# A change to a kernel

A Trainium2 kernel in Tile for eight cores. Each change is traced through the code before it is run; then its result is given, and at the end why.

## The inputs

From the reference program:

~~~python
kernel_name = 'mk_hybrid_d1_jaxref_r8_ecb210'
~~~

The reference program's inputs, by name, type and shape, before any split over the cores:

~~~text
L0_attn_a_x: bfloat16 [4, 1024, 128]
L0_attn_a_Wk: bfloat16 [128, 128]
L0_attn_a_Wq: bfloat16 [128, 128]
L0_attn_a_Wv: bfloat16 [128, 128]
L0_attn_a_Wo: bfloat16 [128, 128]
L0_attn_a_bo: bfloat16 [128]
L0_attn_a_kln_w: bfloat16 [8]
L0_attn_a_kln_b: bfloat16 [8]
L0_attn_a_qln_w: bfloat16 [8]
L0_attn_a_qln_b: bfloat16 [8]
L0_attn_b_ternary_factor_u: bfloat16 [1024, 128]
L0_attn_b_ternary_factor_v: bfloat16 [1024, 128]
L0_ffn_ln1_g: bfloat16 [128]
L0_ffn_ln1_b: bfloat16 [128]
L0_ffn_attn_w: bfloat16 [128, 128]
L0_ffn_ln2_g: bfloat16 [128]
L0_ffn_ln2_b: bfloat16 [128]
L0_ffn_gate_w: bfloat16 [8, 128]
L0_ffn_gate_proj: bfloat16 [8, 512, 128]
L0_ffn_up_proj: bfloat16 [8, 512, 128]
L0_ffn_down_proj: bfloat16 [8, 128, 512]
~~~

## The kernel

This version passes the check below. Parts that the changes do not touch are left out, as marked.

~~~python
from functools import partial as F_
from itertools import chain
import ml_dtypes
import numpy as np
import concourse.tile as tile
from concourse import bass, mybir
from concourse.kernels.custom_comms.operand import DstId, remote_transfer
from concourse.libnrt import (
    PhysicalAddress,
    get_dma_mask_from_physical,
    logical_to_physical_core_id,
)
F32 = mybir.dt.float32
BF = mybir.dt.bfloat16
HF = mybir.dt.float16
AF = mybir.ActivationFunctionType
ALU = mybir.AluOpType
AX = mybir.AxisListType
ET = mybir.EngineType
EPS = 1e-5
GROUPS = [list(range(8))]
SAFE = 75.0
def input_shard_spec():
    return {
        "L0_attn_a_x": (("core_a", "core_b"), None, None),
        "L0_attn_b_ternary_factor_u": ("hbm", None),
        "L0_attn_b_ternary_factor_v": ("hbm", None),
    }
# ... lines 29 to 37 left out
    kk = np.arange(128)[:, None, None]
# ... lines 39 to 46 left out
def kernel(tc, ins, outs):
    nc = tc.nc
    out = outs[0][:]
    W = {k[3:]: v[:] for k, v in ins.items()}
# ... lines 51 to 54 left out
    V, S, G, PE = nc.vector, nc.scalar, nc.gpsimd, nc.tensor
    from contextlib import ExitStack
    with ExitStack() as st:
        con = st.enter_context(tc.tile_pool(name="con", bufs=1))
        psF = st.enter_context(tc.tile_pool(name="psF", bufs=2, space=bass.MemoryType.PSUM))
        psV = st.enter_context(tc.tile_pool(name="psV", bufs=4, space=bass.MemoryType.PSUM))
        sm = st.enter_context(tc.tile_pool(name="sm", bufs=2))
        pd = st.enter_context(tc.tile_pool(name="pd", bufs=2, space=bass.MemoryType.DRAM))
        pstk = ExitStack()
        pf1 = pstk.enter_context(tc.tile_pool(name="pf", bufs=2))
        rst = ExitStack()
        raw = rst.enter_context(tc.tile_pool(name="raw", bufs=1))
        def vps(shape, dt=F32, nm="v"):
            return psV.tile(shape, dt, name=nm, tag="v")
        def fps(nm="f"):
            return psF.tile([128, 2, 512], F32, name=nm, tag="f")
        S.preload_act_table_set("natural_log_exp_and_others")
        xall = raw.tile([128, 8, 128], BF, name="xall")
        nc.sync.dma_start(out=xall[:, 0:4], in_=x[0, 0:512].rearrange("(n p) e -> p n e", p=128))
        nc.scalar.dma_start(out=xall[:, 4:8], in_=x[0, 512:1024].rearrange("(n p) e -> p n e", p=128))
        epst = con.tile([128, 1], F32, name="epst")
        mhalf = con.tile([128, 16], F32, name="mhalf")
        V.memset(epst[:], EPS)
        V.memset(mhalf[:], -0.5)
        LD = nc.sync.dma_start
        ident = con.tile([128, 128], BF, name="ident")
        LD(out=ident[:], in_=nc.inline_tensor(cst["ident"], name="c_ident")[:])
        identh = con.tile([128, 128], HF, name="identh")
        V.tensor_copy(out=identh[:], in_=ident[:])
        wqk = raw.tile([128, 2, 128], BF, name="wqk")
        LD(out=wqk[:, 1], in_=W["attn_a_Wk"])
        LD(out=wqk[:, 0], in_=W["attn_a_Wq"])
        hblk = raw.tile([128, 128], BF, name="hblk")
        LD(out=hblk[:], in_=nc.inline_tensor(cst["hblk"], name="c_hblk")[:])
        wv = raw.tile([128, 128], BF, name="wv")
        LD(out=wv[:], in_=W["attn_a_Wv"])
        hmask = raw.tile([128, 24], BF, name="hmask")
        LD(out=hmask[:], in_=nc.inline_tensor(cst["hmask"], name="c_hmask")[:])
        prm = raw.tile([128, 4, 8], BF, name="prm")
        for i, nm in enumerate(("qln_w", "qln_b", "kln_w", "kln_b")):
            LD(out=prm[:, i], in_=W["attn_a_" + nm].unsqueeze(0).broadcast_to([128, 8]))
        qkp = raw.tile([128, 4], F32, name="qkp")
        causal2 = raw.tile([128, 2, 64], BF, name="causal2")
        LD(out=causal2[:], in_=nc.inline_tensor(cst["causal"], name="c_causal")[:].rearrange("o p f -> p o f"))
        causal = raw.tile([128, 2, 32], BF, name="causal")
        V.tensor_copy(
            out=causal[:].rearrange("p b q -> p (b q)"),
            in_=causal2[:, bass.ds(par, 1)].rearrange("p o f -> p (o f)"),
        )
        aw = raw.tile([128, 128], BF, name="aw")
        LD(out=aw[:], in_=W["ffn_attn_w"])
        gw = raw.tile([8, 128], BF, name="gw")
        LD(out=gw[:], in_=W["ffn_gate_w"])
        wgn = raw.tile([128, 32, 128], BF, name="wgn")
        wun = raw.tile([128, 32, 128], BF, name="wun")
        wdn = raw.tile([128, 8, 512], BF, name="wdn")
        lnp = con.tile([128, 4], BF, name="lnp")
        wo = raw.tile([128, 128], BF, name="wo")
        bo = raw.tile([128, 128], BF, name="bo")
        id32t = con.tile([128, 128], F32, name="id32t")
        xq = raw.tile([128, 2, 2, 128], BF, name="xq")
        xqv = x[0].rearrange("(m q p b) e -> p q m b e", m=2, q=128, p=2, b=2)
        for hf in range(2):
# ... lines 118 to 122 left out
            if hf == 0:
# ... lines 124 to 128 left out
                LD(
                    out=xq[:].rearrange("q m b e -> q m (b e)"),
                    in_=xqv[bass.ds(par, 1)].rearrange("o q m b e -> (o q) m (b e)"),
                )
        fu, fv = W["attn_b_ternary_factor_u"], W["attn_b_ternary_factor_v"]
        fun = con.tile([128, 4, 128], BF, name="fun")
        fvn = con.tile([128, 4, 128], BF, name="fvn")
        LD(out=fun[:], in_=fu.rearrange("(n p) e -> p n e", p=128))
        LD(out=fvn[:], in_=fv.rearrange("(n p) e -> p n e", p=128))
        lnp32 = con.tile([128, 4], F32, name="lnp32")
        xo = con.tile([128, 2, 2, 256], HF, name="xo")
        xr = [con.tile([128, 256], HF, name=f"xr{m}") for m in range(2)]
        gr = [con.tile([128, 256], HF, name=f"gr{m}") for m in range(2)]
        gs = [con.tile([128, 256], HF, name=f"gs{m}") for m in range(2)]
        orv = [con.tile([128, 8, 256], BF, name=f"orv{m}") for m in range(2)]
        omine = [con.tile([128, 256], BF, name=f"omine{m}") for m in range(2)]
        wgT = con.tile([128, 32, 128], HF, name="wgT")
        wuT = con.tile([128, 32, 128], HF, name="wuT")
        wdT = con.tile([128, 32, 128], HF, name="wdT")
        awT = con.tile([128, 128], HF, name="awT")
        gwT = con.tile([128, 8], F32, name="gwT")
        fuT = con.tile([128, 4, 128], HF, name="fuT")
        fvT = con.tile([128, 4, 128], HF, name="fvT")
        def prep_small():
            tp = vps([128, 1024], BF)
            PE.transpose(tp[:, 0:128], aw[:], ident[:])
            PE.transpose(tp[:, 128:136], gw[:], ident[0:8, 0:8])
            V.tensor_copy(out=awT[:], in_=tp[:, 0:128])
            V.tensor_copy(out=gwT[:], in_=tp[:, 128:136])
            V.tensor_copy(out=lnp32[:], in_=lnp[:])
            yield
        def prep_weights(lo, hi):
            wdnv = wdn[:].rearrange("h e (c i) -> h (e c) i", c=4)
            for o in range(lo, hi):
                for src, dst in ((wgn, wgT), (wun, wuT), (wdnv, wdT)):
                    tp = vps([128, 8, 128], BF)
                    for i in range(8):
                        PE.transpose(tp[:, i], src[:, 8 * o + i], ident[:])
                        if i == 3:
                            yield
                    V.tensor_copy(out=dst[:, 8 * o : 8 * o + 8], in_=tp[:])
                    yield
        def prep_b():
            tp = vps([128, 8, 128], BF)
            for i in range(4):
                PE.transpose(tp[:, i], fun[:, i], ident[:])
                PE.transpose(tp[:, 4 + i], fvn[:, i], ident[:])
                if i == 1:
                    yield
            V.tensor_copy(out=fuT[:], in_=tp[:, 0:4])
            V.tensor_copy(out=fvT[:], in_=tp[:, 4:8])
            yield
        def bn(xt, nb, nm):
            s6 = sm.tile([128, nb, 6], F32, name="s6" + nm)
            mv = sm.tile([128, nb, 2], F32, name="mv" + nm)
            for i in range(nb):
                V.bn_stats(out=s6[:, i], in_=xt[:, i])
            for i in range(nb):
                V.bn_aggr(out=mv[:, i], in_=s6[:, i])
            return mv
        x1 = con.tile([128, 4, 128], F32, name="x1")
        x2 = con.tile([128, 4, 128], F32, name="x2")
        A = {}
        SC = float(1.0 / np.sqrt(8.0))
        def attn_setup(pa):
            wm = sm.tile([128, 32], F32, name="wm")
            V.tensor_reduce(
                out=wm[:], in_=wqk[:].rearrange("p a (h s) -> p (a h) s", s=8), axis=AX.X, op=ALU.add
            )
            A["wqkc"] = pa.tile([128, 2, 128], HF, name="wqkc")
            V.scalar_tensor_tensor(
                out=A["wqkc"][:].rearrange("p a (h s) -> p (a h) s", s=8),
                in0=wm[:].unsqueeze(2).broadcast_to([128, 32, 8]), scalar=-0.125,
                in1=wqk[:].rearrange("p a (h s) -> p (a h) s", s=8), op0=ALU.mult, op1=ALU.add,
            )
            pm = sm.tile([128, 4, 8], F32, name="pm")
            V.tensor_tensor(
                out=pm[:], in0=prm[:], in1=hmask[:, 16:24].unsqueeze(1).broadcast_to([128, 4, 8]), op=ALU.mult
            )
            V.tensor_reduce(out=qkp[:], in_=pm[:], axis=AX.X, op=ALU.add)
            A["wqm"] = sm.tile([128, 2, 16], F32, name="wqm")
            for a in range(2):
                V.tensor_tensor(
                    out=A["wqm"][:, a], in0=hmask[:, 0:16], in1=qkp[:, a : a + 1].broadcast_to([128, 16]), op=ALU.mult
                )
            A["kT"] = pa.tile([128, 1024], HF, name="kT")
            A["qm"] = pa.tile([128, 16, 2, 256], HF, name="qm")
            A["va"] = pa.tile([128, 8, 16, 9], BF, name="va")
            V.memset(A["va"][:, :, :, 8:9], 1.0)
            A["xb"] = pa.tile([128, 4, 128], F32, name="xb")
        def guard(pa):
            s2 = sm.tile([128, 4, 8], F32, name="g_s2")
            V.tensor_tensor(out=s2[:], in0=prm[:], in1=prm[:], op=ALU.mult)
            t = sm.tile([128, 4], F32, name="g_t")
            V.tensor_reduce(out=t[:, 0:2], in_=s2[:, 0:4:2], axis=AX.X, op=ALU.max)
            V.tensor_reduce(out=t[:, 2:4], in_=s2[:, 1:4:2], axis=AX.X, op=ALU.add)
            V.scalar_tensor_tensor(
                out=t[:, 0:2], in0=t[:, 0:2], scalar=8.0, in1=t[:, 2:4], op0=ALU.mult, op1=ALU.add
            )
            V.tensor_tensor(out=t[:, 2:3], in0=t[:, 0:1], in1=t[:, 1:2], op=ALU.mult)
            V.tensor_scalar(out=t[:, 3:4], in0=t[:, 2:3], scalar1=SAFE * SAFE * 2.0, scalar2=None, op0=ALU.is_le)
            A["flag"] = pa.tile([128, 1], mybir.dt.int32, name="flag")
            V.tensor_scalar(out=A["flag"][:], in0=t[:, 3:4], scalar1=0.0, scalar2=None, op0=ALU.is_equal)
            A["os"] = pa.tile([128, 4, 128], HF, name="os")
            G.memset(A["os"][:], 0.0)
        def attn_true_max(pa):
            kT, qm, va = A["kT"], A["qm"], A["va"]
            mk = pa.tile([128, 2, 512], BF, name="mk_n")
            nc.sync.dma_start(
                out=mk[:].rearrange("p b k -> p (b k)"),
                in_=nc.inline_tensor(cst["cneg"], name="c_cneg")[:][bass.ds(par, 1)].rearrange("o p f -> p (o f)"),
            )
            ss = pa.tile([128, 1024], F32, name="ss")
            Ps = pa.tile([128, 1024], BF, name="Ps")
            PT = pa.tile([128, 8, 128], BF, name="PT")
            mx = pa.tile([128, 2], F32, name="mx")
            for m in range(2):
                nk = 512 * (m + 1)
                for b in range(2):
                    with tc.For_i(0, 16) as h:
                        sp = [vps([128, 512], F32, "sp") for _ in range(m + 1)]
                        for a in range(m + 1):
                            PE.matmul(
                                sp[a][:], lhsT=qm[:, bass.ds(h, 1), m, 128 * b : 128 * b + 128].rearrange("p o q -> p (o q)"),
                                rhs=kT[:, 512 * a : 512 * a + 512], start=True, stop=True,
                            )
                        V.tensor_tensor(out=ss[:, 512 * m : nk], in0=sp[m][:], in1=mk[:, b], op=ALU.add)
                        if m:
                            V.tensor_copy(out=ss[:, 0:512], in_=sp[0][:])
                        V.tensor_reduce(out=mx[:, 0:1], in_=ss[:, 0:nk], axis=AX.X, op=ALU.max)
                        V.tensor_scalar(out=mx[:, 0:1], in0=mx[:, 0:1], scalar1=-SC, scalar2=None, op0=ALU.mult)
                        S.activation(Ps[:, 0:nk], ss[:, 0:nk], AF.Exp, scale=SC, bias=mx[:, 0:1])
                        tp = vps([128, 8, 128], BF)
                        for kb in range(nk // 128):
                            PE.transpose(tp[:, kb], Ps[:, 128 * kb : 128 * kb + 128], ident[:])
                        V.tensor_copy(out=PT[:, 0 : nk // 128], in_=tp[:, 0 : nk // 128])
                        av = vps([128, 9])
                        for kb in range(nk // 128):
                            PE.matmul(
                                av[:], lhsT=PT[:, kb], rhs=va[:, kb, bass.ds(h, 1)].rearrange("p o s -> p (o s)"),
                                start=(kb == 0), stop=(kb == nk // 128 - 1),
                            )
                        V.reciprocal(out=mx[:, 1:2], in_=av[:, 8:9])
                        V.tensor_scalar(
                            out=A["os"][:, 2 * m + b, bass.ds(h * 8, 8)], in0=av[:, 0:8], scalar1=mx[:, 1:2], scalar2=None, op0=ALU.mult
                        )
            V.memset(A["wqm"][:], 0.0)
        def attn_pro(pa, m):
            xm = xall[:, 4 * m : 4 * m + 4]
            mv = bn(xm, 4, "0")
            rs = sm.tile([128, 4], F32, name="rs0")
            S.activation(rs[:], mv[:, :, 1], AF.Ln, bias=epst[:])
            S.activation(rs[:], rs[:], AF.Exp, scale=-0.5)
            if m == 0:
                attn_setup(pa)
            yield
            xn = pa.tile([128, 4, 128], HF, name=f"xn{m}")
            tp = vps([128, 4, 128], HF)
            for i in range(4):
                V.tensor_scalar(
                    out=xn[:, i], in0=xm[:, i], scalar1=mv[:, i, 0:1], scalar2=rs[:, i : i + 1],
                    op0=ALU.subtract, op1=ALU.mult,
                )
                PE.transpose(tp[:, i], xn[:, i], identh[:])
            xnT = pa.tile([128, 512], HF, name=f"xnT{m}")
            V.tensor_copy(out=xnT[:], in_=tp[:].rearrange("p n e -> p (n e)"))
            yield
            kq = fps("kq")
            kqf = kq[:].rearrange("p a b -> p (a b)")[:, 0:768]
            PE.matmul(kq[:, 0], lhsT=A["wqkc"][:, 1], rhs=xnT[:], start=True, stop=True)
            PE.matmul(
                kq[:, 1, 0:256].rearrange("e (b q) -> e b q", b=2), lhsT=A["wqkc"][:, 0],
                rhs=xnT[:].rearrange("e (q p b) -> e p b q", q=128, p=2, b=2)[:, bass.ds(par, 1)].rearrange(
                    "e o b q -> e (o b) q"
                ),
                start=True, stop=True,
            )
            sq = pa.tile([128, 768], HF, name=f"sq{m}")
            S.activation(sq[:], kqf, AF.Square, scale=0.25)
            yield
            lv = pa.tile([128, 768], F32, name=f"lv{m}")
            for lo, hi in ((0, 512), (512, 768)):
                vp = vps([128, hi - lo], F32, "vp")
                PE.matmul(vp[:], lhsT=hblk[:], rhs=sq[:, lo:hi], start=True, stop=True)
                S.activation(lv[:, lo:hi], vp[:], AF.Ln, bias=epst[:])
            S.activation(lv[:], lv[:], AF.Exp, scale=-0.5)
            yield
            A["fin", m] = (kqf, lv, xnT)
            yield
        def attn_fin(pa, m):
            kqf, lv, xnT = A["fin", m]
            z = pa.tile([128, 768], HF, name=f"z{m}")
            V.tensor_tensor(out=z[:], in0=kqf, in1=lv[:], op=ALU.mult)
            V.tensor_scalar(
                out=A["kT"][:, 512 * m : 512 * m + 512], in0=z[:, 0:512], scalar1=qkp[:, 2:3], scalar2=qkp[:, 3:4],
                op0=ALU.mult, op1=ALU.add,
            )
            for j in range(16):
                (G if j >= 10 else V).tensor_scalar(
                    out=A["qm"][:, j, m], in0=z[:, 512:768], scalar1=A["wqm"][:, 0, j : j + 1],
                    scalar2=A["wqm"][:, 1, j : j + 1], op0=ALU.mult, op1=ALU.add,
                )
            vv = vps([128, 4, 128])
            for i in range(4):
                PE.matmul(vv[:, i], lhsT=xnT[:, 128 * i : 128 * i + 128], rhs=wv[:], start=True, stop=True)
            V.tensor_copy(
                out=A["va"][:, 4 * m : 4 * m + 4, :, 0:8], in_=vv[:].rearrange("p n (h s) -> p n h s", s=8)
            )
        def resid():
            for m in range(2):
                G.tensor_tensor(
                    out=A["xb"][:, 2 * m : 2 * m + 2], in0=xq[:, m],
                    in1=bo[:].unsqueeze(1).broadcast_to([128, 2, 128]), op=ALU.add,
                )
            yield
        def attn_scores(pp, fill):
            kT, qm, va = A["kT"], A["qm"], A["va"]
            avs = []
            todo = []
            started = set()
            def do_av(m, kb, Pv, c):
                av = A["av", m]
                for h in range(4 * c, 4 * c + 4):
                    for b in range(2):
                        PE.matmul(
                            av[:, b, h, 0:9], lhsT=Pv[:, h, b], rhs=va[:, kb, h], start=m not in started,
                            stop=(kb == 4 * m + 3), skip_group_check=True,
                        )
                        started.add(m)
            slot = 0
            for m in range(2):
                A["av", m] = vps([128, 2, 16, 16], F32, "av")
                for kb in range(4 * m + 4):
                    kd = kb - 4 * m
                    qlo = 32 * kd if kd > 0 else 0
                    n = 128 - qlo
                    P = pp.tile([128, 32, 128], BF, name="P")
                    if qlo:
                        G.memzero(P[:, :, 0:qlo])
                    nh = 4 if kd <= 1 else 8
                    for hp in range(16 // nh):
                        sc = fps("sc")
                        w = nh * n
                        for a in range(2):
                            for hh in range(nh // 2):
                                h = nh * hp + a * (nh // 2) + hh
                                PE.matmul(
                                    sc[:, a, hh * 2 * n : (hh + 1) * 2 * n].rearrange("p (b q) -> p b q", b=2),
                                    lhsT=kT[:, 128 * kb : 128 * kb + 128],
                                    rhs=qm[:, h, m].rearrange("p (b q) -> p b q", b=2)[:, :, qlo:128],
                                    start=True, stop=True, skip_group_check=True,
                                )
                        S.activation(
                            P[:, 2 * nh * hp : 2 * nh * (hp + 1), qlo:128].rearrange("p (a c) q -> p a c q", a=2),
                            sc[:, :, 0:w].rearrange("p a (c q) -> p a c q", q=n),
                            AF.Exp, scale=SC,
                        )
                        slot += 1
                        for _ in range(nh // 4):
                            if todo and todo[0][0] <= slot - 2:
                                todo.pop(0)[1]()
                        fill(m, kb, hp)
                    if kd >= 0:
                        reg = P[:].rearrange("p (h b) q -> p h b q", b=2)[:, :, :, qlo : qlo + 32]
                        V.tensor_tensor(
                            out=reg, in0=reg, in1=causal[:].unsqueeze(1).broadcast_to([128, 16, 2, 32]), op=ALU.mult
                        )
                    Pv = P[:].rearrange("p (h b) q -> p h b q", b=2)
                    todo += [(slot, F_(do_av, m, kb, Pv, c)) for c in range(4)]
            for _, f in todo:
                f()
        def attn_tail(m):
            av = A["av", m]
            rc = sm.tile([128, 2, 16], F32, name="rc")
            V.reciprocal(out=rc[:], in_=av[:, :, :, 8])
            o = sm.tile([128, 2, 128], HF, name="o")
            V.tensor_tensor(
                out=o[:].rearrange("p b (h s) -> p b h s", s=8), in0=av[:, :, :, 0:8],
                in1=rc[:].unsqueeze(3).broadcast_to([128, 2, 16, 8]), op=ALU.mult,
            )
            V.copy_predicated(
                out=o[:].rearrange("p b e -> p (b e)"), mask=A["flag"][:].broadcast_to([128, 256]),
                data=A["os"][:, 2 * m : 2 * m + 2].rearrange("p b e -> p (b e)"),
            )
            yield
            tp = vps([128, 2, 128], HF)
            for b in range(2):
                PE.transpose(tp[:, b], o[:, b], identh[:])
            oT = sm.tile([128, 2, 128], HF, name="oT")
            V.tensor_copy(out=oT[:], in_=tp[:])
            yield
            po = vps([128, 2, 128])
            for b in range(2):
                PE.matmul(po[:, b], lhsT=oT[:, b], rhs=wo[:], start=True, stop=True)
            V.tensor_tensor(
                out=x1[:, 2 * m : 2 * m + 2], in0=po[:], in1=A["xb"][:, 2 * m : 2 * m + 2], op=ALU.add
            )
            yield
        def rstd(out_, in_, n, act_rs):
            if act_rs:
                S.activation(out_, in_, AF.Ln)
                S.activation(out_, out_, AF.Exp, scale=-0.5)
            else:
                with tc.high_priority():
                    G.tensor_tensor(out=out_, in0=in_, in1=mhalf[:, 0:n], op=ALU.pow)
        def ffn_pro(pf, xt, R, use_exp=False, act_rs=False):
            mv = bn(xt, 2, "f")
            vv = sm.tile([128, 2, 2], F32, name="vv")
            V.tensor_scalar(out=vv[:, 0], in0=mv[:, :, 1], scalar1=EPS, scalar2=None, op0=ALU.add)
            V.tensor_scalar(
                out=vv[:, 1], in0=mv[:, :, 1], scalar1=1.0 + EPS, scalar2=EPS * EPS, op0=ALU.mult, op1=ALU.add
            )
            rr = sm.tile([128, 2, 2], F32, name="rr")
# ... lines 442 to 444 left out
            y = pf.tile([128, 2, 128], F32, name="y")
            l1 = pf.tile([128, 2, 128], HF, name="l1")
            for i in range(2):
                V.tensor_scalar(
                    out=l1[:, i], in0=xt[:, i], scalar1=mv[:, i, 0:1], scalar2=rr[:, 1, i : i + 1],
                    op0=ALU.subtract, op1=ALU.mult,
                )
            yield
            tp = vps([128, 2, 128], HF)
            for i in range(2):
                PE.transpose(tp[:, i], l1[:, i], identh[:])
            for i in range(2):
                G.tensor_scalar(
                    out=y[:, i], in0=xt[:, i], scalar1=mv[:, i, 0:1], scalar2=rr[:, 0, i : i + 1],
                    op0=ALU.subtract, op1=ALU.mult,
                )
            l1T = pf.tile([128, 2, 128], HF, name="l1T")
            S.activation(l1T[:], tp[:], AF.Identity, bias=lnp32[:, 1:2], scale=lnp32[:, 0:1])
            yield
            yield
            hp = vps([128, 2, 128])
            for i in range(2):
                PE.matmul(hp[:, i], lhsT=l1T[:, i], rhs=awT[:], start=True, stop=True)
            h = pf.tile([128, 2, 128], F32, name="h")
            V.tensor_tensor(out=h[:], in0=hp[:], in1=y[:], op=ALU.add)
            R["acc"] = pf.tile([128, 2, 128], F32, name="acc")
            G.tensor_tensor(out=R["acc"][:], in0=h[:], in1=xt, op=ALU.add)
            mv2 = bn(h, 2, "g")
            r2 = sm.tile([128, 2], F32, name="r2")
            V.tensor_scalar(out=r2[:], in0=mv2[:, :, 1], scalar1=EPS, scalar2=None, op0=ALU.add)
            rstd(r2[:], r2[:], 2, act_rs)
            for _ in range(3):
                yield
            t0 = pf.tile([128, 2, 128], F32, name="t0")
            for i in range(2):
                V.tensor_scalar(
                    out=t0[:, i], in0=h[:, i], scalar1=mv2[:, i, 0:1], scalar2=r2[:, i : i + 1],
                    op0=ALU.subtract, op1=ALU.mult,
                )
            yield
            tq = vps([128, 2, 128])
            for i in range(2):
                PE.transpose(tq[:, i], t0[:, i], id32t[:])
            tT = R["tT"] = pf.tile([128, 256], HF, name="tT")
            tT32 = pf.tile([128, 256], F32, name="tT32")
            V.tensor_scalar(
                out=tT32[:], in0=tq[:].rearrange("p n e -> p (n e)"), scalar1=lnp[:, 2:3], scalar2=lnp[:, 3:4],
                op0=ALU.mult, op1=ALU.add,
            )
            S.activation(
                tT[:], tq[:].rearrange("p n e -> p (n e)"), AF.Identity, bias=lnp32[:, 3:4], scale=lnp32[:, 2:3]
            )
            yield
            yield
            lp = vps([128, 2, 8])
            for i in range(2):
                PE.matmul(lp[:, i], lhsT=tT32[:, 128 * i : 128 * i + 128], rhs=gwT[:], start=True, stop=True)
            lg = sm.tile([128, 2, 8], F32, name="lg")
            V.tensor_copy(out=lg[:], in_=lp[:])
            top = sm.tile([128, 2, 8], F32, name="top")
            for i in range(2):
                V.max(out=top[:, i], in_=lg[:, i])
            s12 = sm.tile([128, 2, 1], F32, name="s12")
            V.tensor_tensor(out=s12[:], in0=top[:, :, 0:1], in1=top[:, :, 1:2], op=ALU.add)
            cw = R["cw"] = sm.tile([128, 2, 8], F32, name="cw")
            V.scalar_tensor_tensor(
                out=cw[:], in0=lg[:], scalar=2.0, in1=s12[:].broadcast_to([128, 2, 8]), op0=ALU.mult, op1=ALU.subtract
            )
            mk = sm.tile([128, 2, 8], F32, name="mk")
            V.tensor_tensor(out=mk[:], in0=lg[:], in1=top[:, :, 1:2].broadcast_to([128, 2, 8]), op=ALU.is_ge)
            if use_exp:
                S.activation(cw[:], cw[:], AF.Exp, scale=-1.0)
                V.tensor_scalar(out=cw[:], in0=cw[:], scalar1=1.0, scalar2=None, op0=ALU.add)
                V.reciprocal(out=cw[:], in_=cw[:])
            else:
                S.activation(cw[:], cw[:], AF.Tanh, scale=0.5)
                V.tensor_scalar(out=cw[:], in0=cw[:], scalar1=0.5, scalar2=0.5, op0=ALU.mult, op1=ALU.add)
            V.tensor_tensor(out=cw[:], in0=cw[:], in1=mk[:], op=ALU.mult)
            yield
        def ffn_both(pf, R, xouts, need, done):
            items = [(m, e) for m in range(2) for e in range(8)]
            st_g, st_a = {}, {}
            def gate(m, e):
                if e == 0:
                    need(m)
                gp = fps("g")
                gv = gp[:].rearrange("p a f -> p (a f)").rearrange("p (c n) -> p c n", n=256)
                for c in range(4):
                    PE.matmul(gv[:, c], lhsT=wgT[:, 4 * e + c], rhs=R[m]["tT"][:], start=True, stop=True)
                sg = st_g[m, e] = pf.tile([128, 4, 256], HF, name="sg", bufs=3)
                S.activation(sg[:], gv, AF.Silu)
            def up_(m, e):
                act = st_a[m, e] = pf.tile([128, 4, 256], HF, name="act", bufs=3)
                for c0 in (0, 2):
                    up = vps([128, 2, 256])
                    for c in range(2):
                        PE.matmul(up[:, c], lhsT=wuT[:, 4 * e + c0 + c], rhs=R[m]["tT"][:], start=True, stop=True)
                    V.tensor_tensor(out=act[:, c0 : c0 + 2], in0=up[:], in1=st_g[m, e][:, c0 : c0 + 2], op=ALU.mult)
            def down(m, e):
                act, cw, acc = st_a[m, e], R[m]["cw"], R[m]["acc"]
# ... lines 545 to 559 left out
                else:
                    oe = pf.tile([128, 2, 128], F32, name="oe", bufs=3)
# ... lines 562 to 577 left out
        def mix(main, *others):
            for _ in main:
                for o in others:
                    next(o, None)
            for o in others:
                for _ in o:
                    pass
        def spread(g, n):
            for _ in g:
                for _ in range(n):
                    yield
        def wait_(n, g):
            for _ in range(n):
                yield
            yield from g
        def mix2(main, *others):
            for _ in main:
                for o in others:
                    next(o, None)
        def run(g):
            for _ in g:
                pass
        def b_pro(cc, xt, m):
            xm = xt[:, 2 * m : 2 * m + 2]
            mv = bn(xm, 2, "b")
            rb = sm.tile([128, 2], F32, name="rb")
# ... lines 604 to 607 left out
            xn = sm.tile([128, 2, 128], HF, name="xnb")
# ... lines 609 to 620 left out
        Gsb = con.tile([128, 8, 128], F32, name="Gsb")
        def attn_b(pb, pb2, pq, cc, xt):
            xf = xo[:].rearrange("p m a f -> p (m a f)")
            live = {}
            def prep_a(cp, nm, lo, hi):
                if lo == 0:
                    live[nm, cp] = pb2.tile([128, 1024], HF, name=nm)
                wt = fuT if nm == "uT" else fvT
                ps = vps([128, hi - lo])
                PE.matmul(ps[:], lhsT=wt[:, cp], rhs=xf[:, lo:hi], start=True, stop=True)
                dst = live[nm, cp][:, lo:hi]
                if nm == "vT":
                    S.copy(dst, ps[:])
                else:
                    V.tensor_copy(out=dst, in_=ps[:])
            def prep_v(cp):
                vT = live["vT", cp]
                v1 = pb.tile([128, 8, 128], HF, name="v1")
# ... lines 639 to 644 left out
                vr = pb2.tile([128, 4, 8, 128], HF, name="vr")
                live["vr", cp] = vr
                vd = pd.tile([128, 1024], HF, name="vd")
# ... lines 648 to 653 left out
            def prep_u(cp):
                uT = live["uT", cp]
                ut = pb2.tile([128, 8, 128], HF, name="ut")
                live["ut", cp] = ut
                tp = vps([128, 8, 128], HF)
                for i in range(8):
                    PE.transpose(tp[:, i], uT[:, 128 * i : 128 * i + 128], identh[:])
                V.tensor_copy(out=ut[:], in_=tp[:])
            def f_mm(cp, sb, th):
                if ("qt", cp) not in live:
                    live["qt", cp] = pb2.tile([128, 2, 8, 2, 512], HF, name="qt")
                qh = live["qh", cp, sb, th] = pq.tile([128, 2, 512], HF, name="qh")
# ... lines 666 to 674 left out
            def f_tr(cp, sb, th):
                V.transpose(
                    out=live["qt", cp][:, th, sb].rearrange("p c f -> p (c f)").bitcast(F32),
                    in_=live["qh", cp, sb, th][:].rearrange("p c f -> p (c f)").bitcast(F32),
                )
            def v2_step(cp, th, s0, s1):
# ... lines 681 to 691 left out
                if ("v2s", cp) not in live:
                    live["v2s", cp] = pb2.tile([128, 2, 512], HF, name="v2s")
# ... lines 694 to 696 left out
            def v1_step(cp, q):
                if q == 0:
                    live["v1p", cp] = [vps([128, 256], F32, f"v1p{g}") for g in range(4)]
                v1p, vr = live["v1p", cp], live["vr", cp]
                qtv = live["qt", cp][:].rearrange("p h s c (J k t) -> p c h J t s k", J=8, t=2)
                for Jr in range(2 * q, 2 * q + 2):
                    J = Jr
                    JB, Jq = J // 4, J % 4
                    for t in range(2):
                        for ci in range(2):
                            for g in range(4):
                                PE.matmul(
                                    v1p[g][64 * ci : 64 * ci + 64].rearrange("p (s k) -> p s k", k=32),
                                    lhsT=vr[32 * g : 32 * g + 32, Jq, 2 * JB + t, 64 * ci : 64 * ci + 64],
                                    rhs=qtv[32 * g : 32 * g + 32, ci, J // 8, J % 8, t],
                                    start=(Jr == 0 and t == 0), stop=(Jr == 15 and t == 1), skip_group_check=True,
                                )
                if q == 7:
                    v1s = pb.tile([128, 8, 4, 32], HF, name="v1s")
                    live["v1s", cp] = v1s
                    for g in range(4):
                        dst = v1s[:, :, g]
                        src = v1p[g][:].rearrange("p (s k) -> p s k", k=32)
                        V.tensor_scalar(out=dst, in0=src, scalar1=2.0**-10, scalar2=None, op0=ALU.mult)
            OWN, PEER = (0, 1, 4, 5), (2, 3, 6, 7)
            def proj(cp, blocks, dst, add=None):
                v1s, v2s = live["v1s", cp], live["v2s", cp]
                nb_ = len(blocks)
                gp = vps([128, nb_, 128])
                for i, tb in enumerate(blocks):
                    o = 128 * (tb % 4)
                    PE.matmul(
                        gp[:, i], lhsT=v2s[:, tb // 4, o : o + 128], rhs=fvn[:, cp],
                        start=(i == 0), stop=False, skip_group_check=True,
                    )
                for i, tb in enumerate(blocks):
                    PE.matmul(
                        gp[:, i], lhsT=v1s[:, tb].rearrange("p g k -> p (g k)"), rhs=fun[:, cp],
                        start=False, stop=True, skip_group_check=True,
                    )
                if add is None:
                    V.tensor_copy(out=dst, in_=gp[:])
                else:
                    V.tensor_tensor(out=dst, in0=gp[:], in1=add, op=ALU.add)
            def proj_all(cp, own):
                d = Gsb[:, 0:4] if own else Gsb[:, 4:8]
                proj(cp, OWN if own else PEER, d, (xt[:] if own else None) if cp == 0 else d)
            def proj_last(m):
                sl = slice(4 + 2 * m, 6 + 2 * m)
                proj(3, PEER[2 * m : 2 * m + 2], gs[m][:].rearrange("p (n e) -> p n e", n=2), Gsb[:, sl])
                send(cc, 2 + m, gr[m], gs[m][:])
                d = Gsb[:, 2 * m : 2 * m + 2]
                proj(3, OWN[2 * m : 2 * m + 2], d, d)
            pend = []
            def steps(*ss):
                for t_ in ss:
                    f_mm(*t_)
                    pend.append(F_(f_tr, *t_))
            with tc.manual_schedule(engines={ET.PE, ET.DVE}):
# ... lines 756 to 758 left out
                prep_a(0, "uT", 0, 512)
                next(bp)
                steps((0, 0, 0), (0, 1, 0))
                next(bp)
                steps((0, 2, 0))
                run(bp)
                pend.pop(0)()
                steps((0, 3, 0))
# ... lines 767 to 780 left out
                for cp in range(4):
                    pv, nx = cp - 1, cp + 1
                    P = [[] for _ in range(8)]
                    if cp:
# ... lines 785 to 789 left out
                        P[4] += [F_(v2_step, pv, 1, 4, 8)]
                        P[5 if cp == 3 else 6] += [F_(proj_all, pv, False), F_(proj_all, pv, True)]
                    if cp < 3:
                        P[3 if cp else 4] += [F_(prep_a, nx, "vT", 0, 512)]
                        P[4] += [F_(prep_a, nx, "vT", 512, 1024)]
                        P[5] += [F_(prep_a, nx, "uT", 0, 512), F_(prep_a, nx, "uT", 512, 1024), F_(prep_v, nx)]
                        P[6] += [F_(prep_u, nx)]
                        P[7] += [F_(v2_step, cp, 0, 0, 8)]
                    else:
                        P[6] += [F_(v2_step, 3, 0, 0, 8)]
                        P[7] += [F_(v1_step, 3, q) for q in range(4)]
                    for bu in range(0 if cp else 4, 8):
                        steps((cp, (2 * bu) % 8, bu // 4), (cp, (2 * bu) % 8 + 1, bu // 4))
                        for f in P[bu]:
# ... lines 804 to 814 left out
                proj_last(1)
        def send(cc, slot, dst, src):
            for arm in tc.SwitchCoreId([ET.Pool], n=512):
                node = arm.node_id_4
# ... lines 819 to 824 left out
                cc.remote_dma_fused(
                    [
                        remote_transfer(
                            dst_ids=[DstId(rid=pa_.rid, pnc=pa_.pnc)], dma_engine_mask=mask,
                            remote_sem=cc.sems[slot].sem, src=src, dst=dst[:],
                        )
                    ]
                )
            cc.wait_inc(cc.sems[slot], 16, acquire=[dst[:]])
        ov = out.rearrange("t (m q p b) e -> m q t (p b e)", m=2, q=128, p=2, b=2)
        def finish(cc, m, xm):
            V.tensor_copy(out=omine[m][:], in_=xm.rearrange("p n e -> p (n e)"))
            cc.remote_dma_broadcast_einops(orv[m][:], omine[m][:], remote_sem=cc.sems[4 + m], repeat="R p f -> S p R f")
        def store(cc, m):
            cc.wait_inc(cc.sems[4 + m], 16, acquire=[orv[m][:]])
            nc.sync.dma_start(
                out=ov[m], in_=orv[m][:].rearrange("q (t p) f -> q t (p f)", p=2)
            )
        shared = [t[:] for t in xr + gr + orv]
        with tc.collective(replica_groups=GROUPS, shared_outs=shared, sems=6) as cc:
            pf = pf1
            R = [{}, {}]
            pa = rst.enter_context(tc.tile_pool(name="pa", bufs=1))
            pp = rst.enter_context(tc.tile_pool(name="pp", bufs=4))
            ap0, ap1 = attn_pro(pa, 0), attn_pro(pa, 1)
            next(ap0)
            guard(pa)
            mix(ap0, ap1)
            unsafe = nc.values_load(A["flag"][0:1, 0:1], min_val=0, max_val=1)
            with tc.If(unsafe > 0):
                attn_fin(pa, 0)
                attn_fin(pa, 1)
                attn_true_max(pa)
            with tc.manual_schedule(engines={ET.PE, ET.DVE, ET.Pool}):
                attn_fin(pa, 0)
                attn_fin(pa, 1)
                pw = chain(prep_small(), prep_weights(0, 2))
                fp0 = chain(resid(), attn_tail(0), ffn_pro(pf, x1[:, 0:2], R[0], use_exp=True))
                def fill(m, kb, hp):
                    if m == 0 and kb == 0 or m == 1 and (kb < 4 and hp % 2 or kb in (4, 5)):
                        next(pw, None)
                    if m == 1 and kb >= 2:
                        next(fp0, None)
                attn_scores(pp, fill)
                run(pw)
                run(fp0)
            with tc.manual_schedule(engines={ET.PE, ET.DVE}):
                pw = chain(prep_weights(2, 4), prep_b())
                ch = chain(attn_tail(1), ffn_pro(pf, x1[:, 2:4], R[1]))
                bq = []
                def need(m):
                    if m:
                        run(ch)
                def done(m):
                    if m == 0:
                        bq.append(spread(b_pro(cc, x2, 0), 3))
                mo = ffn_both(pf, R, [x2[:, 0:2], x2[:, 2:4]], need, done)
                for k, _ in enumerate(mo):
                    next(ch, None)
                    if k % 3:
                        next(pw, None)
                    if bq:
                        next(bq[0], None)
                run(bq[0])
            rst.close()
            pstk.close()
            with tc.tile_pool(name="pb", bufs=1) as pb, tc.tile_pool(name="pb2", bufs=2) as pb2, tc.tile_pool(name="pq", bufs=16) as pq:
                attn_b(pb, pb2, pq, cc, x2)
            with tc.tile_pool(name="pf2", bufs=2) as pf:
                R = [{}, {}]
                x3, x4 = x1, x2
                def x3_(m):
                    V.tensor_tensor(
                        out=x3[:, 2 * m : 2 * m + 2], in0=gr[m][:].rearrange("p (n e) -> p n e", n=2),
                        in1=Gsb[:, 2 * m : 2 * m + 2], op=ALU.add,
                    )
                    yield
                with tc.manual_schedule(engines={ET.PE, ET.DVE}):
                    run(x3_(0))
                    run(ffn_pro(pf, x3[:, 0:2], R[0]))
                    ch = chain(x3_(1), ffn_pro(pf, x3[:, 2:4], R[1]))
                    def need(m):
                        if m:
                            run(ch)
                    def done(m):
                        finish(cc, m, x4[:, 2 * m : 2 * m + 2])
                    for _ in ffn_both(pf, R, [x4[:, 0:2], x4[:, 2:4]], need, done):
                        next(ch, None)
            store(cc, 0)
            store(cc, 1)
~~~

## The check

Each version is built for the chip and then run in the instruction-level simulator with its race detector on. The run must end, and the outputs must be finite and agree with the reference within bounds. A version can fail by a data race, a semaphore race, a deadlock, NaN or inf, wrong values, a read of memory that it has not written, or a refusal by the build. The simulator fills memory that was never written with NaN and refuses most reads of bytes that still belong to an earlier tile. Tile gives a tile its slot at its first write; tiles of one tag take their slots in the order in which the code first writes them, while other ready work may be reordered; a deadlock over slots is found when the kernel is built.

## Change 1, to the kernel above

~~~diff
--- before.py
+++ after.py
@@ -246,15 +246,15 @@
                 nk = 512 * (m + 1)
                 for b in range(2):
                     with tc.For_i(0, 16) as h:
-                        sp = [vps([128, 512], F32, "sp") for _ in range(m + 1)]
+                        sp = fps("sp")
                         for a in range(m + 1):
                             PE.matmul(
-                                sp[a][:], lhsT=qm[:, bass.ds(h, 1), m, 128 * b : 128 * b + 128].rearrange("p o q -> p (o q)"),
+                                sp[:, a], lhsT=qm[:, bass.ds(h, 1), m, 128 * b : 128 * b + 128].rearrange("p o q -> p (o q)"),
                                 rhs=kT[:, 512 * a : 512 * a + 512], start=True, stop=True,
                             )
-                        V.tensor_tensor(out=ss[:, 512 * m : nk], in0=sp[m][:], in1=mk[:, b], op=ALU.add)
+                        V.tensor_tensor(out=ss[:, 512 * m : nk], in0=sp[:, m], in1=mk[:, b], op=ALU.add)
                         if m:
-                            V.tensor_copy(out=ss[:, 0:512], in_=sp[0][:])
+                            V.tensor_copy(out=ss[:, 0:512], in_=sp[:, 0])
                         V.tensor_reduce(out=mx[:, 0:1], in_=ss[:, 0:nk], axis=AX.X, op=ALU.max)
                         V.tensor_scalar(out=mx[:, 0:1], in0=mx[:, 0:1], scalar1=-SC, scalar2=None, op0=ALU.mult)
                         S.activation(Ps[:, 0:nk], ss[:, 0:nk], AF.Exp, scale=SC, bias=mx[:, 0:1])
@@ -293,47 +293,57 @@
             xnT = pa.tile([128, 512], HF, name=f"xnT{m}")
             V.tensor_copy(out=xnT[:], in_=tp[:].rearrange("p n e -> p (n e)"))
             yield
-            kq = fps("kq")
-            kqf = kq[:].rearrange("p a b -> p (a b)")[:, 0:768]
-            PE.matmul(kq[:, 0], lhsT=A["wqkc"][:, 1], rhs=xnT[:], start=True, stop=True)
+            if m == 0:
+                kq = fps("kq")
+                kk, kq_ = kq[:, 0], kq[:, 1, 0:256]
+            else:
+                kk, kq_ = vps([128, 512], F32, "kk")[:], vps([128, 256], F32, "kq_")[:]
+            PE.matmul(kk, lhsT=A["wqkc"][:, 1], rhs=xnT[:], start=True, stop=True)
             PE.matmul(
-                kq[:, 1, 0:256].rearrange("e (b q) -> e b q", b=2), lhsT=A["wqkc"][:, 0],
+                kq_.rearrange("e (b q) -> e b q", b=2), lhsT=A["wqkc"][:, 0],
                 rhs=xnT[:].rearrange("e (q p b) -> e p b q", q=128, p=2, b=2)[:, bass.ds(par, 1)].rearrange(
                     "e o b q -> e (o b) q"
                 ),
                 start=True, stop=True,
             )
+            parts = ((0, 512, kk), (512, 768, kq_))
             sq = pa.tile([128, 768], HF, name=f"sq{m}")
-            S.activation(sq[:], kqf, AF.Square, scale=0.25)
+            for lo, hi, src in parts:
+                S.activation(sq[:, lo:hi], src, AF.Square, scale=0.25)
             yield
             lv = pa.tile([128, 768], F32, name=f"lv{m}")
-            for lo, hi in ((0, 512), (512, 768)):
+            for lo, hi, _ in parts:
                 vp = vps([128, hi - lo], F32, "vp")
                 PE.matmul(vp[:], lhsT=hblk[:], rhs=sq[:, lo:hi], start=True, stop=True)
                 S.activation(lv[:, lo:hi], vp[:], AF.Ln, bias=epst[:])
-            S.activation(lv[:], lv[:], AF.Exp, scale=-0.5)
-            yield
-            A["fin", m] = (kqf, lv, xnT)
+                S.activation(lv[:, lo:hi], lv[:, lo:hi], AF.Exp, scale=-0.5)
+            yield
+            A["fin", m] = (parts, lv, xnT)
             yield
         def attn_fin(pa, m):
-            kqf, lv, xnT = A["fin", m]
+            parts, lv, xnT = A["fin", m]
             z = pa.tile([128, 768], HF, name=f"z{m}")
-            V.tensor_tensor(out=z[:], in0=kqf, in1=lv[:], op=ALU.mult)
+            for lo, hi, src in parts:
+                V.tensor_tensor(out=z[:, lo:hi], in0=src, in1=lv[:, lo:hi], op=ALU.mult)
             V.tensor_scalar(
                 out=A["kT"][:, 512 * m : 512 * m + 512], in0=z[:, 0:512], scalar1=qkp[:, 2:3], scalar2=qkp[:, 3:4],
                 op0=ALU.mult, op1=ALU.add,
             )
-            for j in range(16):
+            for j in (10, 11, 12, 13, 14, 15, 0, 1, 2, 3, 4, 5, 6, 7, 8, 9):
                 (G if j >= 10 else V).tensor_scalar(
                     out=A["qm"][:, j, m], in0=z[:, 512:768], scalar1=A["wqm"][:, 0, j : j + 1],
                     scalar2=A["wqm"][:, 1, j : j + 1], op0=ALU.mult, op1=ALU.add,
                 )
+                if j in (0, 3, 6):
+                    yield
+            yield
             vv = vps([128, 4, 128])
             for i in range(4):
                 PE.matmul(vv[:, i], lhsT=xnT[:, 128 * i : 128 * i + 128], rhs=wv[:], start=True, stop=True)
             V.tensor_copy(
                 out=A["va"][:, 4 * m : 4 * m + 4, :, 0:8], in_=vv[:].rearrange("p n (h s) -> p n h s", s=8)
             )
+            yield
         def resid():
             for m in range(2):
                 G.tensor_tensor(
@@ -385,7 +395,7 @@
                         )
                         slot += 1
                         for _ in range(nh // 4):
-                            if todo and todo[0][0] <= slot - 2:
+                            if todo and todo[0][0] <= slot - 3:
                                 todo.pop(0)[1]()
                         fill(m, kb, hp)
                     if kd >= 0:
@@ -852,16 +862,23 @@
             mix(ap0, ap1)
             unsafe = nc.values_load(A["flag"][0:1, 0:1], min_val=0, max_val=1)
             with tc.If(unsafe > 0):
-                attn_fin(pa, 0)
-                attn_fin(pa, 1)
+                run(attn_fin(pa, 0))
+                run(attn_fin(pa, 1))
                 attn_true_max(pa)
             with tc.manual_schedule(engines={ET.PE, ET.DVE, ET.Pool}):
-                attn_fin(pa, 0)
-                attn_fin(pa, 1)
-                pw = chain(prep_small(), prep_weights(0, 2))
+                pw = prep_weights(0, 2)
+                next(pw)
+                next(pw)
+                run(attn_fin(pa, 0))
+                fin1 = attn_fin(pa, 1)
                 fp0 = chain(resid(), attn_tail(0), ffn_pro(pf, x1[:, 0:2], R[0], use_exp=True))
                 def fill(m, kb, hp):
-                    if m == 0 and kb == 0 or m == 1 and (kb < 4 and hp % 2 or kb in (4, 5)):
+                    if m == 0 and kb > 0:
+                        next(fin1, None)
+                    if m == 1 and kb == 0 and hp == 0:
+                        run(fin1)
+                        run(prep_small())
+                    if m == 1 and kb < 6 and hp % 2:
                         next(pw, None)
                     if m == 1 and kb >= 2:
                         next(fp0, None)
~~~

### Trace

1. Hunks, in order.
 - `attn_true_max`: the score tile moves from m+1 tiles of tag "v" (psV, 4 slots of one bank) to one `fps("sp")` of tag "f" (psF, 2 slots of two banks).
 - `attn_pro`: m=0 keeps its "f" tile; m=1 takes two "v" tiles, `kk` [128,512] and `kq_` [128,256]. Square, Ln and Exp run per part.
 - `attn_fin`: becomes a generator with five yields, reads `parts`, and does j=10..15 first.
 - `attn_scores`: the lag goes from `slot - 2` to `slot - 3`.
 - Main body: two `next(pw)` come first, `fin1` is spread through `fill`, and `prep_small` moves to m=1, kb=0, hp=0.

2. `sp = fps("sp")`: an "f" tile is [128,2,512] fp32, one 2 KiB bank per index a. Each matmul writes `sp[:, a]`, 512 columns, exactly one bank, which is the limit the Trainium skill (PSUM) gives for one matmul output. For m=0 only a=0 is written; is a=1 read? `in0=sp[:, m]` reads index 0, and the copy of `sp[:, 0]` is under `if m:`. For m=1 both are written first. No unwritten bytes are read. Each VectorE add has one PSUM input, with `mk` in SBUF.

3. Slots inside the If. Held across it are kq of m=0 (one "f" slot) and kk, kq_ of m=1 (two "v" slots), because the code after the If reads them again. The loop body needs one "f" tile and two "v" tiles (`tp`, `av`). That totals 2 of 2 "f" and 4 of 4 "v". The two `vv` tiles come earlier and are released by their copies. It fits exactly.

4. "v" tiles through `mix(ap0, ap1)`. With `next(ap0)` already taken, the order of first writes is tp0, tp1, vp0a, vp0b, kk, kq_, vp1a, vp1b. kk and kq_ reuse the slots of tp0 and tp1, whose only reads are the `xnT` copies. vp1a and vp1b reuse those of vp0a and vp0b, read by Ln. No reader of a freed tile is traced behind the tile that wants its slot.

5. Coverage of the parts: 0..512 from `kk`, 512..768 from `kq_`. `sq` and `z` are each written over both ranges before they are read, and each range of `lv` is written before it is read. Exp runs in place on the range that Ln just wrote, and Tile orders it. For m=0 `kq[:, 1, 0:256]` is the same bytes as the old columns 512..768. In `attn_fin` the operands are PSUM `src` and SBUF `lv`, a legal VectorE pair; the GpSimd calls read `z` and `wqm`, both SBUF.

6. Is any call to `attn_fin` left as a bare call, which would now do nothing? The If uses `run(...)` twice, the body `run(attn_fin(pa, 0))`, and m=1 goes through `next(fin1, None)` and `run(fin1)`. `run` is defined before the collective block. None is left bare.

7. Does `fin1` finish before m=1 reads its results? `fill` for m=0 is skipped at kb=0. kb=1 has kd=1, nh=4, four calls; kb=2 and kb=3 have nh=8, two calls each: eight in all. The yields come after j=0, 3, 6, 9 and the `va` copy. So the qm writes end at kb=1 hp=3, `vv` and the `va` copy come at kb=2 hp=0, and exhaustion at hp=1. The m=1, kb=0, hp=0 scores are traced before their `fill`, whose `run(fin1)` would be too late, but by then it is empty. All of `qm[:, h, 1]`, `kT[:, 512:1024]` and `va[:, 4:8]` has earlier writers in the trace.

8. "v" slots at the start of the manual block: kk and kq_ hold two. The wgn tile is completed by the two `next(pw)` calls (transposes 0..3, then 4..7 and the copy), and `vv` of m=0 is copied at once. fin1's first step, at kb=1 hp=0, reads kk and kq_ for the last time. When does av of m=0 first need a slot? The kb=0 items carry 4; they pop when 4 <= slot-3, at slot 7, kb=1 hp=2. The release is traced two calls earlier on the vector queue. No cycle.

9. The longer lag against `P`, bufs=4. Tile i needs every do_av of tile i-4. Pops by slot: kb0 at 7, 8, 9, 9; kb1 at 11, 11, 12, 12; kb2 at 13..16; kb3 at 17..20.
 - m=1 kb0 writes at slot 13 and needs m=0 kb0, done at 9.
 - m=1 kb1 writes at 17 and needs kb1, done at 12.
 - kb2 writes at 21, needs kb2, done at 16; kb3 at 25, needs kb3, done at 20.
 - Then m=1 kb0 is popped at 21..24, and kb4 starts at 29. Its items carry 32, so kb4 is popped at 37 and 38. kb6 at 37 needs m=1 kb2, popped at 29..32; kb7 at 39 needs kb3, popped at 33..36.
 kb5 is popped at 39 and 40, and the rest is flushed after the loop. Every release precedes the need in PE order.

10. Is `attn_tail(0)` traced before the last do_av of m=0? That would read a partial sum without any reported race. The last pop is at slot 20, the end of m=1 kb=1. The first `next(fp0)` is at kb=2 hp=0 and runs `resid`; the tail's read of `av` comes at hp=1, slot 22. The sum is complete. `started` still gives one start per av tile, each alone in its bank, so the zero-region rule of the Trainium skill (PSUM) is kept with the delayed order.

11. `prep_small` now sits at m=1 kb=0 hp=0. Its readers `lnp32`, `awT`, `gwT` are in `ffn_pro`, reached only after resid and the tail, from kb=2 on. The writers come first. (Some lines of `ffn_pro` are left out; the printed readers are all after the tail.)

12. "v" slots in m=1: av0, av1 (first written at slot 21), a half-filled `pw` tile between its yields, and one fp0 tile. av0 is read by attn_tail's first step before fp0 takes any "v" tile, so the peak is at most four. `prep_small`'s tile is copied at once, before av1. `pw` has ten yields left and receives 12 nexts (six kb, hp 1 and 3), so it ends inside the loop, and `run(pw)` covers any rest.

13. Pool order: `G.memzero` of kb=1 is traced before fin1's j=10..15, and neither waits on later work. Those GpSimd ops depend on z, made by the vector queue from tiles complete before the block. The memzeros of kb=2 and 3 take fresh P slots. Nothing circular appears.

14. Weighing. No fault was found. The tightest places are the exact slot fit inside the If (step 3) and the deferred m=1 finish; the riskiest new access is the m=1 score read of `qm[:, h, 1]`, closed by `if m == 0 and kb > 0: next(fin1, None)`, which exhausts the generator in kb=2. The remaining doubt is how the builder treats tiles held across the If with every slot taken. The forecast is a pass.

Verdict before the run: it passes the check (chance of passing: 87 in 100).

### Result

The version passed the check.

## Why change 1 passed

A near version read memory that it had not written, or went out of bounds:

~~~text
concourse.bass_interp.WorkerFailure: Worker process crashed during simulation: 1 (exit code 1), 2 (exit code 1), 3 (exit code 1), 4 (exit code 1), 5 (exit code 1), 6 (exit code 1), 7 (exit code 1), 8 (exit code 1)
Worker 1 raised RuntimeError: Attempt to read data for sbuf tensor lnp32_182 (id: 31) accessed memory that's uninitialized
(The other workers' errors are in this exception's `raised`, and on stderr.)
~~~

From that version to this one:

~~~diff
--- before.py
+++ after.py
@@ -867,5 +867,5 @@
                 attn_true_max(pa)
             with tc.manual_schedule(engines={ET.PE, ET.DVE, ET.Pool}):
-                pw = chain(prep_weights(0, 2), prep_small())
+                pw = prep_weights(0, 2)
                 next(pw)
                 next(pw)
@@ -878,4 +878,5 @@
                     if m == 1 and kb == 0 and hp == 0:
                         run(fin1)
+                        run(prep_small())
                     if m == 1 and kb < 6 and hp % 2:
                         next(pw, None)
~~~

The easiest break was the move of `prep_small`, the writer of `lnp32`, `awT` and `gwT`. The deciding rule, from the check's text and the message: a read traced before any write has no writer to wait for and finds unwritten bytes.

The near version queued it last: `chain(prep_weights(0, 2), prep_small())`. `prep_weights(0, 2)` yields 2 × 3 × 2 = 12 times; two `next(pw)` leave ten. `fill` advances `pw` at hp 1 and 3 of m=1, so the eleventh advance, which enters `prep_small`, falls at kb=5 hp=1, slot 34. `fp0` starts at kb=2 hp=0: one step of `resid`, three of `attn_tail`, then `ffn_pro`. By the yields of `ffn_pro` its fifth step, with `bias=lnp32[:, 1:2]`, falls at kb=4 hp=0, slot 29, five slots before the writer. The message names `lnp32_182` as uninitialized, which fits.

Here `run(prep_small())` at m=1 kb=0 hp=0, slot 13, traces the write sixteen slots before that read. In the original kernel `chain(prep_small(), prep_weights(0, 2))` did so from m=0 kb=0.

The other tight place, scores of m=1 reading `qm`, is held by `if m == 0 and kb > 0`: eight advances exhaust the five yields of `fin1`.

On a chip. No chip run of this version is shown, and a pass in the simulator leaves that open.

The trace in hindsight. The forecast was right. Step 11 decided it: it places `prep_small` at m=1 kb=0 hp=0 and its printed readers after the tail, from kb=2 on. Step 12's count, ten yields left against 12 nexts, is the one that breaks the near version. The slot counts of steps 7 to 10 and 12 recount correctly. Step 11 noted that lines of `ffn_pro` are left out. The pass settles the doubt left in step 14: the builder accepted the slots held across the If.

To carry over. When a generator that initialises shared tiles is moved in, or to the end of, an interleaved chain, count the yields ahead of it against the advances, and check that its writes are traced before the other chain's first read.
